# Attention phase of the fused macaron kernel: set-up and ordering of the GpSimd fills of the stacked q, v and row-maximum buffers

A Trainium2 kernel in raw Bass, reviewed for correctness before it was run.

## The reference

~~~python
import numpy as np
import jax
import jax.numpy as jnp
def _softmax(x, axis=-1):
    return jax.nn.softmax(x, axis=axis)
def _gelu(x):
    return jax.nn.gelu(x, approximate=True)
def _silu(x):
    return jax.nn.silu(x)
def _sigmoid(x):
    return jax.nn.sigmoid(x)
def _layernorm(x, axis=-1, eps=1e-05):
    m = jnp.mean(x, axis=axis, keepdims=True)
    v = jnp.var(x, axis=axis, keepdims=True)
    return (x - m) / jnp.sqrt(v + eps)
def _scatter_add(tgt, idx, src, axis=0):
    return tgt.at[idx].add(src)
def _segment_sum(src, seg, n):
    return jax.ops.segment_sum(src, seg, n)
kernel_name = 'mk_macaron_d1_jaxref_r8_8a7b65'
def setup_inputs(seed: int=0):
    np.random.seed(seed)
    _w = jnp.asarray
    def _L0_attn_setup():
        import jax, jax.numpy as jnp
        import numpy as np
        B, T, C = (8, 256, 128)
        HS = 64
        H = C // HS
        LORA_R = 32
        TD_R = 64
        def _wkv6(r, k, v, w, u):
            n = r.shape[-1]
            decay = jnp.exp(-jnp.exp(w))
            def per_head(rt, kt, vt, dt, uh):
                def step(S, inp):
                    ri, ki, vi, di = inp
                    kv = ki[:, None] * vi[None, :]
                    y = ri @ (S + uh[:, None] * kv)
                    S = di[:, None] * S + kv
                    return (S, y)
                S0 = jnp.zeros((n, n), rt.dtype)
                _, ys = jax.lax.scan(step, S0, (rt, kt, vt, dt))
                return ys
            f = jax.vmap(per_head, in_axes=(0, 0, 0, 0, 0))
            f = jax.vmap(f, in_axes=(0, 0, 0, 0, None))
            return f(r, k, v, decay, u)
        key = jax.random.key(seed)
        ks = jax.random.split(key, 20)
        inp = {'x': jax.random.normal(ks[0], (B, T, C), jnp.float32), 'miu_x': jax.random.uniform(ks[1], (1, 1, C), jnp.float32), 'lambda_': jax.random.uniform(ks[2], (5, 1, 1, C), jnp.float32), 'A_lora': jax.random.normal(ks[3], (C, LORA_R * 5), jnp.float32) * 0.01, 'B_lora': jax.random.normal(ks[4], (5, LORA_R, C), jnp.float32) * 0.01, 'td_miu': -6.0 + 5.0 * jax.random.uniform(ks[5], (1, 1, C), jnp.float32), 'td_A': jax.random.normal(ks[6], (C, TD_R), jnp.float32) * 0.01, 'td_B': jax.random.normal(ks[7], (TD_R, C), jnp.float32) * 0.01, 'u': jax.random.normal(ks[8], (H, HS), jnp.float32) * 0.1, 'Wr': jax.random.normal(ks[9], (C, C), jnp.float32) * 0.02, 'Wk': jax.random.normal(ks[10], (C, C), jnp.float32) * 0.02, 'Wv': jax.random.normal(ks[11], (C, C), jnp.float32) * 0.02, 'Wg': jax.random.normal(ks[12], (C, C), jnp.float32) * 0.02, 'Wo': jax.random.normal(ks[13], (C, C), jnp.float32) * 0.02, 'gn_gamma': jnp.ones((C,), jnp.float32), 'gn_beta': jnp.zeros((C,), jnp.float32)}
        return inp
    _L0_attn_in = _L0_attn_setup()
    def _L0_ffn_setup():
        import jax, jax.numpy as jnp
        import numpy as np
        B, N, D, H, E = (4, 128, 128, 16, 8)
        DK = D // H
        HID = 4 * D
        EPS = 1e-05
        def _layernorm(x, w, b):
            m = jnp.mean(x, axis=-1, keepdims=True)
            v = jnp.mean(jnp.square(x - m), axis=-1, keepdims=True)
            return (x - m) * jax.lax.rsqrt(v + EPS) * w + b
        def _msa(x, w_qkv, w_proj):
            b, n, d = x.shape
            qkv = (x @ w_qkv).reshape(b, n, 3, H, DK)
            q = qkv[:, :, 0].transpose(0, 2, 1, 3)
            k = qkv[:, :, 1].transpose(0, 2, 1, 3)
            v = qkv[:, :, 2].transpose(0, 2, 1, 3)
            attn = jnp.einsum('bhnd,bhmd->bhnm', q, k) * (1.0 / np.sqrt(DK))
            attn = jax.nn.softmax(attn, axis=-1)
            y = jnp.einsum('bhnm,bhmd->bhnd', attn, v)
            y = y.transpose(0, 2, 1, 3).reshape(b, n, d)
            return y @ w_proj
        def _moe_mlp(x, gate_w, gate_b, w1, w2):
            b, n, d = x.shape
            xf = x.reshape(b * n, d)
            logits = xf @ gate_w + gate_b
            one_hot = jax.nn.one_hot(jnp.argmax(logits, axis=-1), E, dtype=xf.dtype)
            h = jax.nn.gelu(jnp.einsum('td,edh->teh', xf, w1), approximate=True)
            y = jnp.einsum('teh,ehd->ted', h, w2)
            out = jnp.einsum('te,ted->td', one_hot, y)
            return out.reshape(b, n, d)
        key = jax.random.key(seed)
        ks = jax.random.split(key, 8)
        s = 0.02
        return {'x': jax.random.normal(ks[0], (B, N, D), jnp.float32), 'ln1_w': jnp.ones((D,), jnp.float32), 'ln1_b': jnp.zeros((D,), jnp.float32), 'w_qkv': jax.random.normal(ks[1], (D, 3 * D), jnp.float32) * s, 'w_proj': jax.random.normal(ks[2], (D, D), jnp.float32) * s, 'ln2_w': jnp.ones((D,), jnp.float32), 'ln2_b': jnp.zeros((D,), jnp.float32), 'gate_w': jax.random.normal(ks[3], (D, E), jnp.float32) * s, 'gate_b': jnp.zeros((E,), jnp.float32), 'w1': jax.random.normal(ks[4], (E, D, HID), jnp.float32) * s, 'w2': jax.random.normal(ks[5], (E, HID, D), jnp.float32) * s}
    _L0_ffn_in = _L0_ffn_setup()
    _d = {'L0_attn_x': _L0_attn_in['x'], 'L0_attn_miu_x': _L0_attn_in['miu_x'], 'L0_attn_lambda_': _L0_attn_in['lambda_'], 'L0_attn_A_lora': _L0_attn_in['A_lora'], 'L0_attn_B_lora': _L0_attn_in['B_lora'], 'L0_attn_td_miu': _L0_attn_in['td_miu'], 'L0_attn_td_A': _L0_attn_in['td_A'], 'L0_attn_td_B': _L0_attn_in['td_B'], 'L0_attn_u': _L0_attn_in['u'], 'L0_attn_Wr': _L0_attn_in['Wr'], 'L0_attn_Wk': _L0_attn_in['Wk'], 'L0_attn_Wv': _L0_attn_in['Wv'], 'L0_attn_Wg': _L0_attn_in['Wg'], 'L0_attn_Wo': _L0_attn_in['Wo'], 'L0_attn_gn_gamma': _L0_attn_in['gn_gamma'], 'L0_attn_gn_beta': _L0_attn_in['gn_beta'], 'L0_ffn_ln1_w': _L0_ffn_in['ln1_w'], 'L0_ffn_ln1_b': _L0_ffn_in['ln1_b'], 'L0_ffn_w_qkv': _L0_ffn_in['w_qkv'], 'L0_ffn_w_proj': _L0_ffn_in['w_proj'], 'L0_ffn_ln2_w': _L0_ffn_in['ln2_w'], 'L0_ffn_ln2_b': _L0_ffn_in['ln2_b'], 'L0_ffn_gate_w': _L0_ffn_in['gate_w'], 'L0_ffn_gate_b': _L0_ffn_in['gate_b'], 'L0_ffn_w1': _L0_ffn_in['w1'], 'L0_ffn_w2': _L0_ffn_in['w2']}
    _x0 = _d['L0_attn_x']
    _d['L0_attn_x'] = jax.random.normal(jax.random.fold_in(jax.random.key(seed), 1), (8, 512, 128), dtype=_x0.dtype)
    del _x0
    return _d
def reference(L0_attn_x, L0_attn_miu_x, L0_attn_lambda_, L0_attn_A_lora, L0_attn_B_lora, L0_attn_td_miu, L0_attn_td_A, L0_attn_td_B, L0_attn_u, L0_attn_Wr, L0_attn_Wk, L0_attn_Wv, L0_attn_Wg, L0_attn_Wo, L0_attn_gn_gamma, L0_attn_gn_beta, L0_ffn_ln1_w, L0_ffn_ln1_b, L0_ffn_w_qkv, L0_ffn_w_proj, L0_ffn_ln2_w, L0_ffn_ln2_b, L0_ffn_gate_w, L0_ffn_gate_b, L0_ffn_w1, L0_ffn_w2):
    def _L0_attn_ref(x, miu_x, lambda_, A_lora, B_lora, td_miu, td_A, td_B, u, Wr, Wk, Wv, Wg, Wo, gn_gamma, gn_beta):
        import jax, jax.numpy as jnp
        import numpy as np
        B, T, C = (8, 256, 128)
        HS = 64
        H = C // HS
        LORA_R = 32
        TD_R = 64
        def _wkv6(r, k, v, w, u):
            n = r.shape[-1]
            decay = jnp.exp(-jnp.exp(w))
            def per_head(rt, kt, vt, dt, uh):
                def step(S, inp):
                    ri, ki, vi, di = inp
                    kv = ki[:, None] * vi[None, :]
                    y = ri @ (S + uh[:, None] * kv)
                    S = di[:, None] * S + kv
                    return (S, y)
                S0 = jnp.zeros((n, n), rt.dtype)
                _, ys = jax.lax.scan(step, S0, (rt, kt, vt, dt))
                return ys
            f = jax.vmap(per_head, in_axes=(0, 0, 0, 0, 0))
            f = jax.vmap(f, in_axes=(0, 0, 0, 0, None))
            return f(r, k, v, decay, u)
        b, t, c = x.shape
        h, n = u.shape
        x_last = jnp.pad(x, ((0, 0), (1, 0), (0, 0)))[:, :t]
        dxa = x_last - x
        xm = x + dxa * miu_x
        lora_h = jnp.tanh(xm @ A_lora).reshape(b, t, 5, -1)
        miu = lambda_ + jnp.einsum('btfi,fic->fbtc', lora_h, B_lora)
        xx = x[None] + dxa[None] * miu
        w_in, k_in, v_in, r_in, g_in = xx
        k = k_in @ Wk.T
        v = v_in @ Wv.T
        r = r_in @ Wr.T
        g = jax.nn.silu(g_in @ Wg.T)
        w = td_miu + jnp.tanh(w_in @ td_A) @ td_B
        def to_heads(z):
            return z.reshape(b, t, h, n).transpose(0, 2, 1, 3)
        y = _wkv6(to_heads(r), to_heads(k), to_heads(v), to_heads(w), u)
        y = y.transpose(0, 2, 1, 3)
        eps = 1e-05 * h
        mean = y.mean(-1, keepdims=True)
        var = y.var(-1, keepdims=True)
        yn = (y - mean) * jax.lax.rsqrt(var + eps)
        yn = yn * gn_gamma.reshape(h, n) + gn_beta.reshape(h, n)
        yn = yn.reshape(b, t, c)
        return yn * g @ Wo.T
    def _L0_ffn_ref(x, ln1_w, ln1_b, w_qkv, w_proj, ln2_w, ln2_b, gate_w, gate_b, w1, w2):
        import jax, jax.numpy as jnp
        import numpy as np
        B, N, D, H, E = (4, 128, 128, 16, 8)
        DK = D // H
        HID = 4 * D
        EPS = 1e-05
        def _layernorm(x, w, b):
            m = jnp.mean(x, axis=-1, keepdims=True)
            v = jnp.mean(jnp.square(x - m), axis=-1, keepdims=True)
            return (x - m) * jax.lax.rsqrt(v + EPS) * w + b
        def _msa(x, w_qkv, w_proj):
            b, n, d = x.shape
            qkv = (x @ w_qkv).reshape(b, n, 3, H, DK)
            q = qkv[:, :, 0].transpose(0, 2, 1, 3)
            k = qkv[:, :, 1].transpose(0, 2, 1, 3)
            v = qkv[:, :, 2].transpose(0, 2, 1, 3)
            attn = jnp.einsum('bhnd,bhmd->bhnm', q, k) * (1.0 / np.sqrt(DK))
            attn = jax.nn.softmax(attn, axis=-1)
            y = jnp.einsum('bhnm,bhmd->bhnd', attn, v)
            y = y.transpose(0, 2, 1, 3).reshape(b, n, d)
            return y @ w_proj
        def _moe_mlp(x, gate_w, gate_b, w1, w2):
            b, n, d = x.shape
            xf = x.reshape(b * n, d)
            logits = xf @ gate_w + gate_b
            one_hot = jax.nn.one_hot(jnp.argmax(logits, axis=-1), E, dtype=xf.dtype)
            h = jax.nn.gelu(jnp.einsum('td,edh->teh', xf, w1), approximate=True)
            y = jnp.einsum('teh,ehd->ted', h, w2)
            out = jnp.einsum('te,ted->td', one_hot, y)
            return out.reshape(b, n, d)
        x = x + _msa(_layernorm(x, ln1_w, ln1_b), w_qkv, w_proj)
        x = x + _moe_mlp(_layernorm(x, ln2_w, ln2_b), gate_w, gate_b, w1, w2)
        return x
    x = L0_attn_x
    x = x + 0.5 * _L0_ffn_ref(_layernorm(x, axis=-1), L0_ffn_ln1_w, L0_ffn_ln1_b, L0_ffn_w_qkv, L0_ffn_w_proj, L0_ffn_ln2_w, L0_ffn_ln2_b, L0_ffn_gate_w, L0_ffn_gate_b, L0_ffn_w1, L0_ffn_w2)
    x = x + _L0_attn_ref(_layernorm(x, axis=-1), L0_attn_miu_x, L0_attn_lambda_, L0_attn_A_lora, L0_attn_B_lora, L0_attn_td_miu, L0_attn_td_A, L0_attn_td_B, L0_attn_u, L0_attn_Wr, L0_attn_Wk, L0_attn_Wv, L0_attn_Wg, L0_attn_Wo, L0_attn_gn_gamma, L0_attn_gn_beta)
    x = x + 0.5 * _L0_ffn_ref(_layernorm(x, axis=-1), L0_ffn_ln1_w, L0_ffn_ln1_b, L0_ffn_w_qkv, L0_ffn_w_proj, L0_ffn_ln2_w, L0_ffn_ln2_b, L0_ffn_gate_w, L0_ffn_gate_b, L0_ffn_w1, L0_ffn_w2)
    return x
_drawn_inputs = setup_inputs
def setup_inputs(seed=0):
    import zlib
    import numpy as np
    out = dict(_drawn_inputs(seed))
    spreads = {'L0_attn_gn_gamma': (1.0, 0.6),
     'L0_attn_gn_beta': (0.0, 0.8),
     'L0_ffn_ln1_w': (1.0, 0.6),
     'L0_ffn_ln1_b': (0.0, 0.8),
     'L0_ffn_ln2_w': (1.0, 0.6),
     'L0_ffn_ln2_b': (0.0, 2.0),
     'L0_ffn_gate_b': (0.0, 0.289)}
    factors = {'L0_attn_miu_x': 8.0,
     'L0_attn_lambda_': 4.852,
     'L0_attn_A_lora': 8.0,
     'L0_attn_B_lora': 8.0,
     'L0_attn_td_miu': 5.08,
     'L0_attn_td_A': 64.0,
     'L0_attn_td_B': 64.0,
     'L0_attn_u': 8.0,
     'L0_attn_Wr': 3.679,
     'L0_attn_Wk': 3.702,
     'L0_attn_Wv': 3.674,
     'L0_attn_Wg': 3.674,
     'L0_attn_Wo': 3.692,
     'L0_ffn_w_qkv': 8.0,
     'L0_ffn_w_proj': 8.0}
    for name, (base, spread) in spreads.items():
        noise = np.random.default_rng([zlib.crc32(name.encode()), seed]).standard_normal(out[name].shape)
        drawn = base * np.exp(spread * noise) if base else spread * noise
        out[name] = jnp.asarray(drawn.astype(out[name].dtype))
    for name, factor in factors.items():
        out[name] = (out[name] * factor).astype(out[name].dtype)
    return out
~~~

## The kernel before

This version failed with a data race:

~~~text
RaceCondition: Serialization hazard (Pool instruction with Q7 core 0 writing SBUF partitions 32-47 then Pool instruction with Q7 core 2 writing SBUF partitions 32-47): the earlier instruction is Pool instruction #50 and engine Pool is only synchronized with Pool instructions through #43 when the current instruction issues; two Q7 cores both reading, or both writing, the same 16 SBUF partitions at the same time can corrupt data and hang the Pool engine (seen on trn2 hardware). Make the Pool engine wait for the earlier instruction's completion before it issues the current one.
Earlier instruction:
I-1180 :  PL Memset out=[dt.float32@q_stack3_940_set+32768:[[1024, 1], [1, 1024]]] mode=Const constant=0  update:S[q_set_959]++1
Current instruction:
I-1182 :  PL Memset out=[dt.float32@v_stack0_945_set:[[512, 128], [1, 512]]] mode=Const constant=0  update:S[v_set_960]++1
~~~

Parts that the change does not touch are left out, as marked.

~~~python
from contextlib import ExitStack
import concourse.bass as bass
from concourse import mybir
F32 = mybir.dt.float32
BF16 = mybir.dt.bfloat16
I32 = mybir.dt.int32
ALU = mybir.AluOpType
ACT = mybir.ActivationFunctionType
AX_X = mybir.AxisListType.X
ds = bass.ds
P = 128
B, T = 8, 512
TOK = B * T
NT = TOK // P
TPB = T // P
H, DK = 16, 8
GROUP = 4
NG = H // GROUP
F32R = mybir.dt.float32r
SPLITS = 2
ROWS = SPLITS * SPLITS * DK
ZEROROW = ROWS
MAXROW = ZEROROW + 1
STACK = MAXROW + SPLITS
HALF = 64
VW = 32
E, HID = 8, 512
HC = HID // P
SLOTS = TOK // P + E
EPS = 1e-5
RING = 4
SL = 8
ST = NT // SL
SW = ST * P
def own(nc, name):
    return f"{name}_{nc.next_id()}"
class Phase(ExitStack):
# ... lines 38 to 40 left out
    def semaphore(self, name):
        self.semaphores.append(self.nc.alloc_semaphore(own(self.nc, name)))
# ... lines 43 to 67 left out
class LayerNorm:
    def __init__(self, nc, ctx, name, tiles, eps, width=P, bufs=1):
        self.nc, self.tiles, self.eps, self.width, self.bufs = nc, tiles, eps, width, bufs
        def sb(what, shape, dt=F32):
            return ctx.enter_context(nc.sbuf_tensor(own(nc, f"{name}_{what}"), shape, dt))
# ... lines 73 to 77 left out
        def sem(what):
            return ctx.semaphore(f"{name}_{what}")
# ... lines 80 to 128 left out
def load_constants(nc, ctx, d, x_all, padding, xs):
    s = {}
    def sb(name, shape, dt=F32):
        s[name] = ctx.enter_context(nc.sbuf_tensor(own(nc, name), shape, dt))
# ... lines 133 to 161 left out
    loaded, rest_loaded = ctx.semaphore("constants_loaded"), ctx.semaphore("rest_loaded")
    s["x_loaded"] = [ctx.semaphore("x_loaded0"), ctx.semaphore("x_loaded1")]
    cast = ctx.semaphore("ident_cast")
    zeros_set, zeroed = ctx.semaphore("zeros_set"), ctx.semaphore("zeroed")
# ... lines 166 to 204 left out
def qkv_phase(nc, ps, s, x_all, z_all, v_all, qd, kd, load=None):
    with Phase(nc) as ctx:
        def sb(name, shape, dt=F32):
            return ctx.enter_context(nc.sbuf_tensor(own(nc, name), shape, dt))
        sems = []
        def sem(name):
            x = ctx.semaphore(name)
            sems.append(x)
            return x
        def sbs(name, shape, dt=F32):
            return [sb(f"{name}{i}", shape, dt) for i in range(2)]
        def sem(name):
            return ctx.semaphore(name)
        lna = LayerNorm(nc, ctx, "lna", ST, EPS, bufs=2)
        lnb = LayerNorm(nc, ctx, "lnb", ST, EPS, bufs=2)
        zn, hT = sbs("zn", [P, ST, P]), sbs("hT", [P, SW])
        parts = {k: sbs(k + "_parts", [P, SPLITS, SW], F32R) for k in "qk"}
        ones_set, turned, h_ready = sem("ones_set"), sem("turned"), sem("h_ready")
        made = {k: sem(k + "_made") for k in "qkv"}
        high, low = ({k: sem(k + w) for k in "qk"} for w in ("_high", "_low"))
        v_kept, stored = sem("v_kept"), {k: [sem(k + "_stored0"), sem(k + "_stored1")] for k in "qk"}
        psT, psV = [ps[:, i, :] for i in range(2)], [ps[:, 6 + i, :] for i in range(2)]
        psX = {"q": [ps[:, 2 + i, :] for i in range(2)], "k": [ps[:, 4 + i, :] for i in range(2)]}
        with nc.Block() as block:
            @block.sync
            def _(sp):
                def step(j, i, present):
                    o = 1 - i
                    if present(3):
                        for k, dram in (("q", qd), ("k", kd)):
                            after(sp, low[k], j, 3)
                            sp.dma_start(dram.rearrange("(c i) h t -> (i h) c t", i=DK)[:, :, ds((j - 3) * SW, SW)],
                                         parts[k][o][:].bitcast(F32)).then_inc(stored[k][o], 16)
                if load is not None:
                    load[0](sp)
                pipeline(sp, SL, 3, step)
                for k in "qk":
                    for i in range(2):
                        sp.wait_ge(stored[k][i], 16 * SL // 2)
                if load is not None:
                    load[1](sp)
            @block.vector
            def _(vec):
                v = nc.vector
                def step(j, i, present):
                    o = 1 - i
                    if present(0):
                        if load is not None:
                            after_same_parity(vec, s["x_loaded"][i], j, i)
                        lna.center(vec, j, x_all[:, ds(j * ST, ST), :], i)
                    if present(1):
                        lna.wait_done(vec, j - 1)
                        lnb.center(vec, j - 1, z_all[:, ds((j - 1) * ST, ST), :], o)
                    if present(3):
                        for k in "qk":
                            after(vec, high[k], j, 3)
                            v.tensor_tensor(parts[k][o][:, 1, :], psX[k][o], parts[k][o][:, 0, :].bitcast(F32),
                                            ALU.subtract).then_inc(low[k], 1)
                    if present(0):
                        lna.variance(vec, j, i)
                    if present(1):
                        lnb.variance(vec, j - 1, o)
                pipeline(vec, SL, 3, step)
            @block.scalar
            def _(act):
                a = nc.scalar
                def step(j, i, present):
                    o = 1 - i
                    if present(3):
                        for k in "qk":
                            after(act, made[k], j, 3)
                            after_same_parity(act, stored[k][o], j - 3, o, 2)
                            a.activation(parts[k][o][:, 0, :], psX[k][o], ACT.Copy).then_inc(high[k], 1)
                    if present(0):
                        lna.squares(act, j, i)
                    if present(1):
                        lnb.squares(act, j - 1, o)
                    if present(2):
                        after(act, turned, j, 2)
                        after(act, made["v"], j, 4)
                        a.activation(hT[i][:], psT[i], ACT.Identity, bias=s["ln1_b"][:, 0:1],
                                     scale=s["ln1_w"][:, 0:1]).then_inc(h_ready, 1)
                    if present(3):
                        after(act, made["v"], j, 3)
                        if isinstance(j, int) and j == 3:
                            act.wait_ge(ones_set, 1)
                        a.activation(v_all[:, ds((j - 3) * ST, ST), :, 0:DK],
                                     psV[o].rearrange("p (t h d) -> p t h d", h=H, d=DK), ACT.Copy).then_inc(v_kept, 1)
                pipeline(act, SL, 3, step)
            @block.gpsimd
            def _(pool):
                g = nc.gpsimd
                def step(j, i, present):
                    o = 1 - i
                    if present(0):
                        lna.scale(pool, j, z_all[:, ds(j * ST, ST), :], i)
                    if present(1):
                        free = [] if isinstance(j, int) and j < 3 else [(turned, j - 2)]
                        lnb.scale(pool, j - 1, zn[o][:], o, *free)
                lna.start(pool)
                lnb.start(pool)
                g.memset(v_all[:, :, :, DK:], 1.0).then_inc(ones_set, 1)
                pipeline(pool, SL, 1, step)
            @block.tensor
            def _(pe):
                t = nc.tensor
                def step(j, i, present):
                    o = 1 - i
                    if present(3):
                        after(pe, h_ready, j, 3)
                        for m, k in enumerate("qk"):
                            after(pe, low[k], j, 5)
                            t.matmul(psX[k][o], s["w_qkv"][:, m * P:(m + 1) * P], hT[o][:],
                                     start=True, stop=True).then_inc(made[k], 1)
                        after(pe, v_kept, j, 5)
                        for q in range(ST):
                            last = t.matmul(psV[o][:, q * P:(q + 1) * P], hT[o][:, q * P:(q + 1) * P],
                                            s["w_qkv"][:, 2 * P:], start=True, stop=True)
                        last.then_inc(made["v"], 1)
                    if present(2):
                        lnb.wait_done(pe, j - 2)
                        for q in range(ST):
                            last = t.transpose(psT[i][:, q * P:(q + 1) * P], zn[i][:, q, :], s["ident"][:])
                        last.then_inc(turned, 1)
                pipeline(pe, SL, 3, step)
def attention_phase(nc, ps, s, v_all, y_all, qd, kd):
    with Phase(nc) as ctx:
        def sb(name, shape, dt=F32):
            return ctx.enter_context(nc.sbuf_tensor(own(nc, name), shape, dt))
        def sem(name):
            return ctx.semaphore(name)
        PAIRS = GROUP // 2
        qs = [sb(f"q_stack{i}", [P, PAIRS, T], F32R) for i in range(NG)]
        ks = [sb(f"k_stack{i}", [P, PAIRS, T], F32R) for i in range(NG)]
        vs = [sb(f"v_stack{i}", [P, TPB, GROUP, VW]) for i in range(NG)]
        probs = [sb(f"probs{i}", [P, GROUP, T]) for i in range(2)]
        maxima = [sb(f"maxima{i}", [P, 2, PAIRS, TPB]) for i in range(2)]
        NMAX = 2 * SPLITS * PAIRS * TPB
        neg_wide = sb("neg_wide", [P, P], F32R)
        neg_parts = neg_wide[:, 0:NMAX].rearrange("p (e a m) -> p e a m", e=2, a=SPLITS)
        max_rows = [sb(f"max_rows{i}", [P, P], F32R) for i in range(2)]
        oT = sb("oT", [P, T])
        inv = sb("inv", [P, TPB, GROUP])
        k_set, q_set, v_set = sem("k_set"), sem("q_set"), sem("v_set")
        loaded = [sem(f"stack_loaded{i}") for i in range(NG)]
        pool_passed, pe_passed = sem("pool_passed"), sem("pe_passed")
        v_staged = sem("v_staged")
        s_ready, s_read = sem("s_ready"), sem("s_read")
        e_ready, e_read = sem("e_ready"), sem("e_read")
        pv_unit = sem("pv_unit")
        split_step, split_done, rows_turned, rows_kept, rows_placed = (
            sem("split_step"), sem("split_done"), sem("rows_turned"), sem("rows_kept"), sem("rows_placed"))
        o_kept, o_turned, inv_ready, o_done = sem("o_kept"), sem("o_turned"), sem("inv_ready"), sem("o_done")
        psS = ps[:, 0:4, :]
        RINGS, FIRST_RING = 3, 4
        psO = ps[:, 7, :]
        PER_LOAD = 16 * 12
        PLACED = 16 * 2
        E_ORDER = (1, 0, 3, 2)
        RING = []
        for u in range(TPB):
            RING += [("e", u, 0), ("e", u, 1)]
            if u == 1:
                RING.append(("o",))
            if u == 2:
                RING.append(("m",))
            RING += [("e", u, 2), ("e", u, 3)]
        assert len(RING) % RINGS == 0
        def ring(*user):
            return ps[:, FIRST_RING + RING.index(user) % RINGS, :]
        def half(h):
            return slice(HALF * (h % 2), HALF * (h % 2) + STACK)
        def score_rows(h):
            return slice(HALF * (h % 2), HALF * (h % 2) + MAXROW)
        def bodies(eng, step):
            for g in range(NG):
                step(0, g, True, False)
            with eng.Fori(1, B - 1) as b:
                for g in range(NG):
                    step(b, g, False, False)
            for g in range(NG):
                step(B - 1, g, False, True)
        with nc.Block() as block:
            @block.sync
            def _(sp):
                def load_group(b, g):
                    def rows(dram, first, count, e):
                        heads = dram.rearrange("c (n p e) t -> c n p e t", p=PAIRS, e=2)
                        return heads[first:first + count, g, :, e, ds(b * T, T)]
                    for e in range(2):
                        for a in range(SPLITS):
                            row = HALF * e + a * SPLITS * DK
                            sp.dma_start(qs[g][row:row + SPLITS * DK, :, :].bitcast(F32),
                                         rows(qd, 0, SPLITS * DK, e)).then_inc(loaded[g], 16)
                            for at in (row, row + DK):
                                sp.dma_start(ks[g][at:at + DK, :, :].bitcast(F32),
                                             rows(kd, a * DK, DK, e)).then_inc(loaded[g], 16)
                for g in range(NG):
                    load_group(0, g)
                with sp.Fori(1, B) as b:
                    for g in range(NG):
                        sp.wait_ge(e_ready, GROUP * TPB * (NG * b + g - NG + 1))
                        load_group(b, g)
            @block.gpsimd
            def _(pool):
                g_ = nc.gpsimd
                for i in range(NG):
                    for e in range(2):
                        g_.memset(qs[i][HALF * e + ZEROROW:HALF * e + MAXROW, :, :].bitcast(F32), 0.0).then_inc(q_set, 1)
                for i in range(NG):
                    g_.memset(vs[i][:], 0.0).then_inc(v_set, 1)
                g_.memset(neg_wide[:, NMAX:].bitcast(F32), 0.0).then_inc(v_set, 1)
                def stage(b, g):
                    g_.tensor_copy(vs[g][:, :, :, 0:DK + 1],
                                   v_all[:, ds(b * TPB, TPB), g * GROUP:(g + 1) * GROUP, :]).then_inc(v_staged, 1)
                def place(g, i, count):
                    wait_apart(pool, pool_passed, (rows_kept, count))
                    for e in range(2):
                        at, rows = HALF * e + MAXROW, SPLITS * PAIRS * TPB
                        pool.dma_start(qs[g][at:at + SPLITS, :, :].bitcast(F32),
                                       max_rows[i][e * rows:(e + 1) * rows, :].bitcast(F32)).then_inc(rows_placed, 16)
                def split_max(i, group):
                    m = maxima[i][:].rearrange("p e h q -> p e (h q)")
                    turned = [] if isinstance(group, int) and group == 0 else [(rows_turned, group)]
                    wait_apart(pool, pool_passed, (s_read, 8 * group + 8), *turned)
                    g_.tensor_copy(neg_parts[:, :, 0, :], m).then_inc(split_step, 1)
                    wait_apart(pool, pool_passed, (split_step, group + 1))
                    g_.tensor_tensor(neg_parts[:, :, 1, :], m, neg_parts[:, :, 0, :].bitcast(F32),
                                     ALU.subtract).then_inc(split_done, 1)
                pool.wait_ge(v_set, NG + 1)
                for g in range(NG):
                    stage(0, g)
                split_max(0, 0)
                place(0, 0, 1)
                split_max(1, 1)
                def step(b, g, first, last):
                    if not (last and g == NG - 1):
                        place((g + 1) % NG, (g + 1) % 2, NG * b + g + 2)
                    if not first or g > 0:
                        bb, gg = (b, g - 1) if g else (b - 1, NG - 1)
                        if not last or g == 0:
                            pool.wait_ge(pv_unit, TPB * (NG * b + g))
                            stage(bb + 1, gg)
                    if not (last and g >= NG - 2):
                        split_max(g % 2, NG * b + g + 2)
                bodies(pool, step)
            @block.tensor
            def _(pe):
                t = nc.tensor
                def score(g, u, h, count):
                    if h % 2 == 0 and not (isinstance(count, int) and count < 2):
                        pe.wait_ge(s_read, count - 1)
                    mm = t.matmul(psS[:, h, :], qs[g][score_rows(h), h // 2, u * P:(u + 1) * P],
                                  ks[g][score_rows(h), h // 2, :], start=True, stop=True)
                    if h % 2:
                        mm.then_inc(s_ready, 1)
                def ring_free(b, g, first, *user):
                    G = NG * b + g
                    at = RING.index(user) - RINGS
                    if at < 0 and first and g == 0:
                        return
                    if at >= 0 and RING[at] == ("o",) and first and g == 0:
                        at -= RINGS
                    group = G if at >= 0 else G - 1
                    before = RING[at]
                    if before[0] == "e":
                        pe.wait_ge(e_read, GROUP * TPB * group + GROUP * before[1] + before[2] + 1)
                    elif before[0] == "o":
                        pe.wait_ge(o_done, group)
                    else:
                        pe.wait_ge(rows_kept, group + 2)
                def exponent(b, g, first, u, n):
                    h = E_ORDER[n]
                    ring_free(b, g, first, "e", u, n)
                    t.matmul(ring("e", u, n), ks[g][half(h), h // 2, u * P:(u + 1) * P], qs[g][half(h), h // 2, :],
                             start=True, stop=True).then_inc(e_ready, 1)
                def pv(g, u, unit):
                    pe.wait_ge(e_read, 4 * unit + 4)
                    for h in range(GROUP):
                        last = t.matmul(psO[VW * h:VW * (h + 1), :], vs[g][:, u, h, :], probs[u % 2][:, h, :],
                                        start=(u == 0), stop=(u == TPB - 1))
                    last.then_inc(pv_unit, 1)
                def turn_max(count):
                    pe.wait_ge(split_done, count)
                    t.transpose(ring("m")[:, 0:P], neg_wide[:].bitcast(F32), s["ident"][:]).then_inc(rows_turned, 1)
                def turn_o(count):
                    pe.wait_ge(o_kept, count)
                    for q in range(TPB):
                        last = t.transpose(ring("o")[:, q * P:(q + 1) * P], oT[:, q * P:(q + 1) * P], s["ident"][:])
                    last.then_inc(o_turned, 1)
                pe.wait_ge(k_set, 2 * NG)
                pe.wait_ge(q_set, 2 * NG)
                pe.wait_ge(v_set, NG + 1)
                for i in range(2):
                    pe.wait_ge(loaded[i], PER_LOAD)
                    for u in range(TPB):
                        for h in range(GROUP):
                            score(i, u, h, 8 * i + 2 * u + h // 2)
                    if i == 0:
                        turn_max(1)
                def step(b, g, first, last):
                    G = NG * b + g
                    ahead = not (last and g >= NG - 2)
                    g2, b2 = (g + 2) % NG, (b if g < 2 else b + 1)
                    for u in range(TPB):
                        if u == 0:
                            pe.wait_ge(rows_placed, PLACED * (G + 1))
                            if ahead:
                                pe.wait_ge(loaded[g2], PER_LOAD * (b2 + 1))
                        unit = TPB * G + u
                        def ahead_score(h):
                            if ahead:
                                score(g2, u, h, 8 * (G + 2) + 2 * u + h // 2)
                        ahead_score(0)
                        exponent(b, g, first, u, 0)
                        ahead_score(1)
                        exponent(b, g, first, u, 1)
                        if u == 1 and not (first and g == 0):
                            ring_free(b, g, first, "o")
                            turn_o(G)
                        if u == 2 and not (last and g == NG - 1):
                            ring_free(b, g, first, "m")
                            turn_max(G + 2)
                        ahead_score(2)
                        exponent(b, g, first, u, 2)
                        ahead_score(3)
                        if u > 0:
                            if u == 1:
                                pe.wait_ge(v_staged, G + 1)
                                if not (first and g == 0):
                                    pe.wait_ge(o_kept, G)
                            pv(g, u - 1, unit - 1)
                        elif not (first and g == 0):
                            pv((g - 1) % NG, TPB - 1, unit - 1)
                        exponent(b, g, first, u, 3)
                bodies(pe, step)
                pv(NG - 1, TPB - 1, TPB * NG * B - 1)
                turn_o(NG * B)
            @block.scalar
            def _(act):
                a = nc.scalar
                def keep_rows(i, count):
                    act.wait_ge(rows_turned, count)
                    if not (isinstance(count, int) and count < 3):
                        act.wait_ge(rows_placed, PLACED * (count - 2))
                    a.activation(max_rows[i][0:NMAX, :], ring("m")[0:NMAX, 0:P], ACT.Copy).then_inc(rows_kept, 1)
                def keep_o(count):
                    act.wait_ge(pv_unit, TPB * count)
                    if not (isinstance(count, int) and count < 2):
                        act.wait_ge(o_turned, count - 1)
                    a.activation(oT[:], psO, ACT.Copy).then_inc(o_kept, 1)
                keep_rows(0, 1)
                def step(b, g, first, last):
                    G = NG * b + g
                    for u in range(TPB):
                        unit = TPB * G + u
                        for n, h in enumerate(E_ORDER):
                            if u == 0 and n == 3 and not (first and g == 0):
                                keep_o(G)
                            if u == 2 and n == 2 and not (last and g == NG - 1):
                                keep_rows((g + 1) % 2, G + 2)
                            act.wait_ge(e_ready, 4 * unit + n + 1)
                            if n == 0 and not (first and g == 0 and u < 2):
                                act.wait_ge(pv_unit, unit - 1)
                            a.activation(probs[u % 2][:, h, :], ring("e", u, n), ACT.Exp,
                                         scale=float(DK) ** -0.5).then_inc(e_read, 1)
                bodies(act, step)
                keep_o(NG * B)
            @block.vector
            def _(vec):
                v = nc.vector
                for i in range(NG):
                    for e in range(2):
                        v.memset(ks[i][HALF * e + ZEROROW:HALF * e + STACK, :, :].bitcast(F32), 1.0).then_inc(k_set, 1)
                def reduce_pair(i, u, pair, group):
                    vec.wait_ge(s_ready, 8 * group + 2 * u + pair + 1)
                    if u == 0 and pair == 0 and not (isinstance(group, int) and group < 2):
                        vec.wait_ge(split_done, group - 1)
                    v.tensor_reduce(maxima[i][:, :, pair, u:u + 1], psS[:, 2 * pair:2 * pair + 2, :], AX_X,
                                    ALU.max, negate=True).then_inc(s_read, 1)
                def normalize(b, g, count):
                    vec.wait_ge(o_turned, count)
                    if not (isinstance(count, int) and count == 1):
                        vec.wait_ge(o_done, count - 1)
                    o = ring("o").rearrange("p (q h w) -> p q h w", q=TPB, h=GROUP)
                    v.reciprocal(inv[:], o[:, :, :, DK]).then_inc(inv_ready, 1)
                    vec.wait_ge(inv_ready, count)
                    v.tensor_tensor(y_all[:, ds(b * TPB, TPB), g * GROUP * DK:(g + 1) * GROUP * DK].rearrange(
                        "p q (h d) -> p q h d", h=GROUP), o[:, :, :, 0:DK],
                        inv[:].unsqueeze(3).broadcast_to([P, TPB, GROUP, DK]), ALU.mult).then_inc(o_done, 1)
                for i in range(2):
                    for u in range(TPB):
                        for pair in range(PAIRS):
                            reduce_pair(i, u, pair, i)
                def step(b, g, first, last):
                    G = NG * b + g
                    ahead = not (last and g >= NG - 2)
                    for u in range(TPB):
                        if ahead:
                            reduce_pair(g % 2, u, 0, G + 2)
                        if u == 1 and not (first and g == 0):
                            bb, gg = (b, g - 1) if g else (b - 1, NG - 1)
                            normalize(bb, gg, G)
                        if ahead:
                            reduce_pair(g % 2, u, 1, G + 2)
                bodies(vec, step)
                normalize(B - 1, NG - 1, NG * B)
def project_phase(nc, ps, s, x_all, z_all, y_all, logits):
    with Phase(nc) as ctx:
        def sb(name, shape, dt=F32):
            return ctx.enter_context(nc.sbuf_tensor(own(nc, name), shape, dt))
        def sem(name):
            return ctx.semaphore(name)
# ... lines 618 to 725 left out
def route_phase(nc, ps, s, rows, logits, slot, expert, xs):
    with Phase(nc) as ctx:
        def sb(name, shape, dt=F32):
            return ctx.enter_context(nc.sbuf_tensor(own(nc, name), shape, dt))
        def sem(name):
            return ctx.semaphore(name)
# ... lines 732 to 802 left out
def expert_phase(nc, ps, s, expert, xs, ys):
    with Phase(nc) as ctx:
        def sb(name, shape, dt=F32):
            return [ctx.enter_context(nc.sbuf_tensor(own(nc, f"{name}{i}"), shape, dt)) for i in range(2)]
        def sem(name):
            return ctx.semaphore(name)
# ... lines 809 to 812 left out
        xt = [ctx.enter_context(nc.sbuf_tensor(own(nc, f"xt{i}"), [P, P + 1], F32)) for i in range(RING)]
        x_loaded = [sem(f"x_loaded{i}") for i in range(RING)]
        yt = [ctx.enter_context(nc.sbuf_tensor(own(nc, f"yt{i}"), [P, P], F32)) for i in range(RING)]
        number = [ctx.enter_context(nc.sbuf_tensor(own(nc, f"number{i}"), [P, 1], I32)) for i in range(RING)]
# ... lines 817 to 914 left out
def combine_phase(nc, x_all, y_all, ys, out):
    with Phase(nc) as ctx:
        y_loaded = [ctx.semaphore(f"y_loaded{j}") for j in range(SL)]
        added, stored = ctx.semaphore("added"), ctx.semaphore("stored")
# ... lines 919 to 942 left out
class Signal:
    def __init__(self, nc, ctx, name, per=1):
        self.sem, self.per = ctx.semaphore(name), per
# ... lines 946 to 952 left out
F_W, F_K, F_V, F_R, F_G = range(5)
LORA = 32
NH, HS = 2, 64
BLOCK = 32
DIAG_LEVELS = 5
LEVELS = 7
GN_EPS = 1e-5 * NH
def turn_phase(nc, ps, s, x_all, y_all, ys, zT):
    with Phase(nc) as ctx:
        ln = LayerNorm(nc, ctx, "lnr", ST, EPS, bufs=2)
        normed = [ctx.enter_context(nc.sbuf_tensor(own(nc, f"r_normed{i}"), [P, ST, P], F32)) for i in range(2)]
        y_loaded = [ctx.semaphore(f"y_loaded{i}") for i in range(2)]
        added, turned, kept, zero = (ctx.semaphore(n) for n in ("added", "r_turned", "r_kept", "r_zero"))
# ... lines 966 to 1013 left out
def recurrence_phase(nc, ps, s, x_all, zT):
    with Phase(nc) as ctx:
        def sb(name, shape, dt=F32):
            return ctx.enter_context(nc.sbuf_tensor(own(nc, "r_" + name), shape, dt))
# ... lines 1018 to 1024 left out
        passed = {e: ctx.semaphore("r_passed_" + e) for e in ("vec", "pool", "pe")}
# ... lines 1026 to 1073 left out
        started, halved = ctx.semaphore("r_started"), ctx.semaphore("r_halved")
# ... lines 1075 to 1442 left out
MIU_BANK = (2, 3, 0, 1, 2)
TD_BANK, W_BANK, K_BANK, V_BANK, R_BANK, G_BANK = 3, 0, 1, 3, 2, 0
LEVEL_BANK = 4
KT_BANK, KV_BANK, Y_BANK, YT_BANK, OUT_BANK = 6, 7, 6, 7, 6
ORDER = (("scan", "start"), ("mix", "lora"), ("tail", "norm"), ("scan", "level1"), ("mix", "shift0"),
# ... lines 1448 to 1452 left out
def program(nc, d, out):
    with Phase(nc) as ctx:
        def sb(name, shape, dt=F32):
            return ctx.enter_context(nc.sbuf_tensor(own(nc, name), shape, dt))
        ps = ctx.enter_context(nc.psum_tensor("ps", [P, 8, 512], F32))
# ... lines 1458 to 1460 left out
        qd = nc.dram_tensor("q_split", (SPLITS * DK, H, TOK), F32, kind="Internal").ap()
        kd = nc.dram_tensor("k_split", (SPLITS * DK, H, TOK), F32, kind="Internal").ap()
        xs = [nc.dram_tensor(f"sorted{i}", (SLOTS * P, P + 1), F32, kind="Internal").ap() for i in range(2)]
        ys = nc.dram_tensor("expert_out", (TOK, P), F32, kind="Internal").ap()
        s, *load = load_constants(nc, ctx, d, x_all, rows, xs)
        logits, slot, expert = sb("logits", [P, NT, E]), sb("slot", [P, NT], I32), sb("expert", [P, SLOTS], I32)
        def ffn(copy, load=None):
            with ExitStack() as inner:
                v_all = inner.enter_context(nc.sbuf_tensor(own(nc, "v_all"), [P, NT, H, DK + 1], F32))
# ... lines 1470 to 1475 left out
        with ExitStack() as inner:
            zT = inner.enter_context(nc.sbuf_tensor("zT", [P, B, T + 1], F32))
# ... lines 1478 to 1481 left out
_INS = ['L0_attn_x', 'L0_ffn_w_proj', 'L0_ffn_ln1_w', 'L0_ffn_ln1_b', 'L0_ffn_ln2_w', 'L0_ffn_ln2_b',
        'L0_attn_miu_x', 'L0_attn_A_lora', 'L0_attn_B_lora', 'L0_attn_td_miu', 'L0_attn_td_A', 'L0_attn_td_B',
        'L0_attn_u', 'L0_attn_gn_gamma', 'L0_attn_gn_beta', 'L0_ffn_gate_w', 'L0_ffn_gate_b', 'L0_ffn_w1', 'L0_ffn_w2']
def kernel(**inputs):
# ... lines 1486 to 1491 left out
    def give(name, a):
        a = _np.ascontiguousarray(a)
        arrays[f"in_{name}"] = a
        d[name] = nc.dram_tensor(f"in_{name}", a.shape, _mybir.dt.from_np(a.dtype), kind="ExternalInput").ap()
# ... lines 1496 to 1506 left out
    give("counts", _np.tile(_np.arange(SLOTS, dtype=_np.float32), (P, 1)))
    give("token", _np.arange(TOK, dtype=_np.float32).reshape(NT, P).T)
    give("restart", _np.tile((_np.arange(E * NT) % NT != 0).astype(_np.float32), (P, 1)))
# ... lines 1510 to 1515 left out
    out = nc.dram_tensor("out_0", (8, 512, 128), _mybir.dt.float32, kind="ExternalOutput").ap()
# ... lines 1517 to 1520 left out
~~~

## The change

The attention phase stacks split q and k rows in SBUF with a zero row, rows of ones and two rows of negated row maxima, so that one matmul gives the shifted exponent. GpSimd clears the zero rows of the q stacks, then the v stacks and the unused columns of `neg_wide`. The change makes GpSimd wait for all eight q-stack fills before it starts the full-height fills, so that no two Q7 cores write the same sixteen partitions at once. The rest of the phase, with its score look-ahead and three-bank PSUM ring, stays as it was.

~~~diff
--- before.py
+++ after.py
@@ -410,8 +410,9 @@
                 g_ = nc.gpsimd
                 for i in range(NG):
                     for e in range(2):
                         g_.memset(qs[i][HALF * e + ZEROROW:HALF * e + MAXROW, :, :].bitcast(F32), 0.0).then_inc(q_set, 1)
+                pool.wait_ge(q_set, 2 * NG)
                 for i in range(NG):
                     g_.memset(vs[i][:], 0.0).then_inc(v_set, 1)
                 g_.memset(neg_wide[:, NMAX:].bitcast(F32), 0.0).then_inc(v_set, 1)
                 def stage(b, g):
~~~

## The check

The check is the build for the chip, then a run in the instruction-level simulator with its race detector on. The run must end, and the outputs must be finite and agree with the reference within bounds. The ways it can end:

A. it passes
B. a data race: two accesses to the same memory (SBUF, PSUM or DRAM) that nothing orders, a PSUM bank conflict among them
C. a semaphore race: a wait that different increments can meet, or an increment or clear that is not ordered with a wait and can change what the wait sees
D. deadlock or hang: instructions wait on each other for ever, whether the build finds the cycle, the simulator stops, or the run times out
E. NaN or inf turns up in an output or on the way
F. wrong values: finite, but they differ from the reference by more than the check allows
G. a read of memory that was never written or still holds another tile's data, or an access out of bounds
H. the build refuses the kernel: no space, an operand or instruction that the hardware rules do not allow, or a check of the builder such as low-precision accumulation
I. the chip stops the program with an error

## The review, before the run

**The changed lines.** The q fills start at partitions 32 and 96 with one row each, so the tool maps each to Q7 core 0. The `vs` fills span 128 partitions, so core 2 owns 32-47. `pool.wait_ge(q_set, 2 * NG)` waits for 8. The loop makes 4 × 2 increments and nothing else raises `q_set`, so every q fill is complete. The fills after it, `stage` and `split_max` all start at partition 0 and span 128 partitions, so the core mapping is constant. The reported hazard is closed.

The old run stopped at these fills, so nothing later in this phase is vouched for by it.

**Checked and found safe.**
- Score banks 0-3: `s_read >= count - 1` covers the pair's use two counts earlier; `s_ready` and `s_read` both advance 8 per group.
- `maxima`: reuse waits `split_done >= group - 1`. `neg_wide`: reuse waits `rows_turned >= group`.
- `max_rows`: `rows_placed >= PLACED * (count - 2)` covers the DMA that read the slot two groups back.
- `qs`/`ks` reload: `e_ready >= 16 * (4b + g - 3)` is exactly the end of that group's exponents in the previous batch. `PER_LOAD` matches 12 DMAs.
- `probs`: `pv_unit >= unit - 1` frees the buffer. `psO`: `o_kept >= G` precedes the next group's first PV matmul.
- `vs`: `pv_unit >= TPB * G` precedes restaging.
- Uninitialised reads: rows 0-32 for scores and 0-34 for exponents are all written, and `neg_wide` and `vs` are filled to full width.
- Layout: `(e a m)` in `neg_parts` matches the DMA into `[2, PAIRS, T]`.

**The PSUM ring, banks 4-6.** `RING` has 18 entries: e00 e01 e02 e03 e10 e11 o e12 e13 e20 e21 m e22 e23 e30 e31 e32 e33. "o" has index 6, "m" index 11 and ("e",3,0) index 14. Each user waits for the entry three places earlier.

Group 0 has no "o", and `ring_free` handles that by stepping back another three. First use of bank 6 in group 0 returns early, but `rows_placed >= 32` already implies that the first maxima were read.

The last group has no "m". PE skips `turn_max` and ACT skips `keep_rows` under `not (last and g == NG - 1)`. `ring_free` does not receive `last` and has no matching exception.

At b = 7, g = 3, G = 31, `exponent(..., 3, 0)` computes `at = 14 - 3 = 11`. `RING[11]` is ("m",), so it executes `pe.wait_ge(rows_kept, group + 2)`, a wait for 33.

Increments of `rows_kept`: one from `keep_rows(0, 1)` and one for each G = 0..30, which makes 32. `place` agrees, since its highest wait is 32. Nothing can supply the 33rd.

**Consequence.** PE stops before the exponent of unit 127, with `e_ready` at 31 × 16 + 12 = 508. ACT waits for 509. The vector engine waits in `normalize(B - 1, NG - 1, 32)` for `o_turned >= 32`, which PE issues only after its bodies. GpSimd and SP run out of work, so nothing frees PE. This happens in the first attention phase, before project, route, expert and recurrence run.

**Other risks.** An unseen ordering fault earlier in this phase could be reported first, for example around `wait_apart`, whose body is not shown. The partial-partition Pool rule could also bite in hidden later phases, but those come after the stall.

The place that deserves the least trust is `ring_free` for ("e", 3, 0) in the last group. The missing case is the mirror of the one written for "o" in the first group.

Chances: A 4%, B 5%, C 2%, D 85%, E 1%, F 1%, G 1%, H 1%, I 0%.

Forecast: D

## The result

The version deadlocked.

~~~text
DeadlockException: Deadlock detected!
simulate(): machine quiescent with 40 timeline(s) still parked — deadlock:
  core 0 I-2793: parked on DeviceAcquire { device: Engine { engine: PE, component: WAIT_STAGE }, role: OTHER, parts: DeviceParts { mask: 65535, mode: 0 } }
  core 0 I-2793: parked on SemWait { wait: SyncWait { sync_type: semaphore, id: 125, ant_name: Some("rows_kept_976"), wait_mode: sem_ge_imm, wait_value: Some(33), wait_reg: None }, receive_overhead_ns: 29 }
  core 0 I-2795: parked on DeviceAcquire { device: Engine { engine: PE, component: WAIT_STAGE }, role: OTHER, parts: DeviceParts { mask: 65535, mode: 0 } }
  core 0 I-2797: parked on DeviceAcquire { device: Engine { engine: PE, component: WAIT_STAGE }, role: OTHER, parts: DeviceParts { mask: 65535, mode: 0 } }
  core 0 I-2799: parked on DeviceAcquire { device: Engine { engine: PE, component: WAIT_STAGE }, role: OTHER, parts: DeviceParts { mask: 65535, mode: 0 } }
  core 0 I-2800: parked on DeviceAcquire { device: Engine { engine: PE, component: WAIT_STAGE }, role: OTHER, parts: DeviceParts { mask: 65535, mode: 0 } }
  core 0 I-2801: parked on DeviceAcquire { device: Engine { engine: PE, component: WAIT_STAGE }, role: OTHER, parts: DeviceParts { mask: 65535, mode: 0 } }
  core 0 I-2802: parked on DeviceAcquire { device: Engine { engine: PE, component: WAIT_STAGE }, role: OTHER, parts: DeviceParts { mask: 65535, mode: 0 } }
  core 0 I-2804: parked on DeviceAcquire { device: Engine { engine: PE, component: WAIT_STAGE }, role: OTHER, parts: DeviceParts { mask: 65535, mode: 0 } }
  core 0 I-2808: parked on DeviceAcquire { device: Engine { engine: PE, component: ISSUE_QUEUE }, role: OTHER, parts: DeviceParts { mask: 65535, mode: 0 } }
  core 0 I-3534: parked on SemWait { wait: SyncWait { sync_type: semaphore, id: 119, ant_name: Some("e_ready_970"), wait_mode: sem_ge_imm, wait_value: Some(509), wait_reg: None }, receive_overhead_ns: 4 }
  core 0 I-3935: parked on SemWait { wait: SyncWait { sync_type: semaphore, id: 128, ant_name: Some("o_turned_979"), wait_mode: sem_ge_imm, wait_value: Some(32), wait_reg: None }, receive_overhead_ns: 11 }
  core 0 I-3951: parked on SemWait { wait: SyncWait { sync_type: semaphore, id: 97, ant_name: Some("barrier_Pool_Activation_PE_DVE_SP_release"), wait_mode: sem_ge_imm, wait_value: Some(1), wait_reg: None }, receive_overhead_ns: 0 }
  core 0 I-3953: parked on SemWait { wait: SyncWait { sync_type: semaphore, id: 96, ant_name: Some("barrier_Pool_Activation_PE_DVE_SP_gather"), wait_mode: sem_ge_im
~~~

## The repair

A later version passed the same check. Against the failing version:

~~~diff
--- before.py
+++ after.py
@@ -453,36 +453,38 @@
             def _(pe):
                 t = nc.tensor
                 def score(g, u, h, count):
                     if h % 2 == 0 and not (isinstance(count, int) and count < 2):
                         pe.wait_ge(s_read, count - 1)
                     mm = t.matmul(psS[:, h, :], qs[g][score_rows(h), h // 2, u * P:(u + 1) * P],
                                   ks[g][score_rows(h), h // 2, :], start=True, stop=True)
                     if h % 2:
                         mm.then_inc(s_ready, 1)
-                def ring_free(b, g, first, *user):
+                def ring_free(b, g, first, last, *user):
                     G = NG * b + g
                     at = RING.index(user) - RINGS
                     if at < 0 and first and g == 0:
                         return
                     if at >= 0 and RING[at] == ("o",) and first and g == 0:
+                        at -= RINGS
+                    if at >= 0 and RING[at] == ("m",) and last and g == NG - 1:
                         at -= RINGS
                     group = G if at >= 0 else G - 1
                     before = RING[at]
                     if before[0] == "e":
                         pe.wait_ge(e_read, GROUP * TPB * group + GROUP * before[1] + before[2] + 1)
                     elif before[0] == "o":
                         pe.wait_ge(o_done, group)
                     else:
                         pe.wait_ge(rows_kept, group + 2)
-                def exponent(b, g, first, u, n):
+                def exponent(b, g, first, last, u, n):
                     h = E_ORDER[n]
-                    ring_free(b, g, first, "e", u, n)
+                    ring_free(b, g, first, last, "e", u, n)
                     t.matmul(ring("e", u, n), ks[g][half(h), h // 2, u * P:(u + 1) * P], qs[g][half(h), h // 2, :],
                              start=True, stop=True).then_inc(e_ready, 1)
                 def pv(g, u, unit):
                     pe.wait_ge(e_read, 4 * unit + 4)
                     for h in range(GROUP):
                         last = t.matmul(psO[VW * h:VW * (h + 1), :], vs[g][:, u, h, :], probs[u % 2][:, h, :],
                                         start=(u == 0), stop=(u == TPB - 1))
                     last.then_inc(pv_unit, 1)
                 def turn_max(count):
@@ -511,39 +513,39 @@
                         if u == 0:
                             pe.wait_ge(rows_placed, PLACED * (G + 1))
                             if ahead:
                                 pe.wait_ge(loaded[g2], PER_LOAD * (b2 + 1))
                         unit = TPB * G + u
                         def ahead_score(h):
                             if ahead:
                                 score(g2, u, h, 8 * (G + 2) + 2 * u + h // 2)
                         ahead_score(0)
-                        exponent(b, g, first, u, 0)
+                        exponent(b, g, first, last, u, 0)
                         ahead_score(1)
-                        exponent(b, g, first, u, 1)
+                        exponent(b, g, first, last, u, 1)
                         if u == 1 and not (first and g == 0):
-                            ring_free(b, g, first, "o")
+                            ring_free(b, g, first, last, "o")
                             turn_o(G)
                         if u == 2 and not (last and g == NG - 1):
-                            ring_free(b, g, first, "m")
+                            ring_free(b, g, first, last, "m")
                             turn_max(G + 2)
                         ahead_score(2)
-                        exponent(b, g, first, u, 2)
+                        exponent(b, g, first, last, u, 2)
                         ahead_score(3)
                         if u > 0:
                             if u == 1:
                                 pe.wait_ge(v_staged, G + 1)
                                 if not (first and g == 0):
                                     pe.wait_ge(o_kept, G)
                             pv(g, u - 1, unit - 1)
                         elif not (first and g == 0):
                             pv((g - 1) % NG, TPB - 1, unit - 1)
-                        exponent(b, g, first, u, 3)
+                        exponent(b, g, first, last, u, 3)
                 bodies(pe, step)
                 pv(NG - 1, TPB - 1, TPB * NG * B - 1)
                 turn_o(NG * B)
             @block.scalar
             def _(act):
                 a = nc.scalar
                 def keep_rows(i, count):
                     act.wait_ge(rows_turned, count)
                     if not (isinstance(count, int) and count < 3):
~~~

## Which parts matter

Each of these was run through the same check:

- only the part of the repair at lines 462 to 462 (from `def ring_free(b, g, first, *user):`) of the failing version: was refused by the build ("ValueError: (0, 0) is not in list /   line 381, in bodies: step(0, g, True, False) /   line 520, in step: exponent(b, g, first, u, 0)")
- the repair without its part at lines 462 to 462 (from `def ring_free(b, g, first, *user):`) of the failing version: was refused by the build ("ValueError: (False, 'e', 0, 0) is not in list /   line 381, in bodies: step(0, g, True, False) /   line 522, in step: exponent(b, g, first, last, u, 0)")
- the repair without its part at lines 468 to 468 (from `at -= RINGS`) of the failing version: deadlocked, as before

## Why

**The fault.** The added line `pool.wait_ge(q_set, 2 * NG)` did its work, and the run then reached a fault that was already in the code. It sits in `ring_free`, on the tensor engine. That function takes the entry `RINGS` (3) places earlier in `RING` as the previous user of a PSUM bank, and waits for that user's reader.

`RING` has 18 entries, with "o" at index 6, "m" at 11 and ("e", 3, 0) at 14. So `exponent` for u = 3, n = 0 finds `RING[11]`, which is `("m",)`, and runs `pe.wait_ge(rows_kept, group + 2)`.

In the last group, b = 7, g = 3 and G = 4 × 7 + 3 = 31, so the wait asks for 33. This group has no "m". The tensor engine skips `turn_max` and the scalar engine skips `keep_rows`, both under `not (last and g == NG - 1)`. `ring_free` is not given `last` and has no such exception.

`rows_kept` is raised once by `keep_rows(0, 1)` and once in each group G = 0 to 30, which makes 32. The 33rd increment does not exist in any engine's code.

**Order of events.**
- PE, in the last group, has issued the exponents of units 0 to 126, which is 127 × 4 = 508 increments of `e_ready`. It then stops at the wait on `rows_kept` for 33, before the first exponent of unit 127.
- ACT made its 32nd and last increment of `rows_kept` in group 30. It now stands at `act.wait_ge(e_ready, 4 * unit + n + 1)` with 4 × 127 + 1 = 509.
- The vector engine stands in the final `normalize(B - 1, NG - 1, NG * B)` on `o_turned` for 32. PE issues that transpose, `turn_o(NG * B)`, only after its bodies.

ACT and the vector engine wait for PE, and PE waits for an increment that nobody makes. The message shows all three values: `rows_kept_976` 33, `e_ready_970` 509 and `o_turned_979` 32. The parked barrier semaphores fit engines that have finished the block, although the message does not name those engines.

**What removes it.** The cure is the new test on `("m",)`, `last` and `g == NG - 1`, with its `at -= RINGS`. In the last group `at` goes from 11 to 8, which is ("e", 1, 3), the real previous user of bank 6 there. The wait becomes `e_read` for 16 × 31 + 4 + 3 + 1 = 504. PE has already waited for 504 in `pv` at u = 2 of that group (4 × 125 + 4), so the new wait holds nothing up. This is a true ordering on the bank's last reader and not a wait merely dropped.

The runs of parts agree. Without the step back the kernel deadlocked as before. The new parameter in `ring_free` and the changed calls only carry `last` to the test. With the signature changed alone, the calls hand "e" to `last` and the lookup fails on `(0, 0)`. With the signature left out, the lookup fails on `(False, 'e', 0, 0)`.

The fills, the q-stack wait and the scores have no part in the deadlock. The version before the change holds the same `ring_free` lines, so it should stop at the same wait if its race were ignored; that is not run.

**Not settled.** The deadlocked run says nothing about the phases after this one. The later version's pass covers them in that version.

## On a chip

A chip would hang too: the code holds 32 increments of `rows_kept` and a wait for 33, so the tensor engine would never pass that wait. The Trainium skill's page "Debugging Trainium Hangs" lists unsatisfiable semaphore waits among the causes of kernel hangs and describes the execute timeout that follows; no chip run is shown.

## The review in hindsight

The review was right in cause and letter. The deciding step was to write out all 18 entries of `RING`, look for an entry whose predecessor is conditional, and find that ("e", 3, 0) leans on "m". It then put numbers to the last group: a wait for 33 against 1 + 31 = 32 increments. The cross-check with `place`, whose highest wait is 32, confirmed that the rest of the code agrees on 32.

It also followed the stop outwards and predicted 509 on `e_ready` and 32 on `o_turned`, both of which stand in the message. Two habits led there. It treated the earlier race as having hidden everything later in the phase. It also compared the exception written for "o" in the first group with the missing one for "m" in the last. No real flaw shows in the steps that the run tested.

## What to carry to other kernels

When a ring of buffers is shared by users that some trips skip, check each slot's "previous user" wait in every trip that skips a user; here those are the first and the last. Count the increments over all trips and compare them with the highest value any wait asks for. A change that clears one early report can uncover code that has not yet run to its end, so review that code as new. Where one end of a loop has a special case, look for its mirror at the other end.
